# A change to a kernel

A Trainium2 kernel in raw Bass. Each change is traced through the code before it is run; then its result is given, and at the end why.

## The inputs

The reference program's inputs, by name, type and shape:

~~~text
x: float32 [16, 128, 128]
ctx_1024: float32 [16, 128, 128]
L0_attn_gamma1: float32 [128]
L0_attn_beta1: float32 [128]
L0_attn_wq: float32 [128, 16, 8]
L0_attn_wk: float32 [128, 16, 8]
L0_attn_wv: float32 [128, 16, 8]
L0_attn_wo: float32 [16, 8, 128]
L0_attn_w1: float32 [128, 512]
L0_attn_b1: float32 [512]
L0_attn_w2: float32 [512, 128]
L0_attn_b2: float32 [128]
L0_xattn_q_w: float32 [128, 128]
L0_xattn_q_b: float32 [128]
L0_xattn_kv_w: float32 [256, 128]
L0_xattn_kv_b: float32 [256]
L0_xattn_qn_w: float32 [8]
L0_xattn_qn_b: float32 [8]
L0_xattn_kn_w: float32 [8]
L0_xattn_kn_b: float32 [8]
L0_xattn_out_w: float32 [128, 128]
L0_xattn_out_b: float32 [128]
L0_ffn_W1: float32 [8, 128, 512]
L0_ffn_b1: float32 [8, 512]
L0_ffn_W2: float32 [8, 512, 128]
L0_ffn_b2: float32 [8, 128]
~~~

## The kernel

This version passes the check below. Parts that the changes do not touch are left out, as marked.

~~~python
from contextlib import ExitStack
import numpy as np
import concourse.bass as bass
from concourse import mybir
F32 = mybir.dt.float32
BF16 = mybir.dt.bfloat16
I32 = mybir.dt.int32
U32 = mybir.dt.uint32
ALU = mybir.AluOpType
ACT = mybir.ActivationFunctionType
AX = mybir.AxisListType
P = 128
B = 16
H = 16
HD = 8
GB = 4
G = B // GB
W = GB * P
NTOK = B * P
NF = 4
# ... lines 21 to 26 left out
TERMS_K = (0, 0, 0, 1, 1, 2)
TERMS_Q = (0, 1, 2, 0, 1, 0)
KROWS = HD * len(TERMS_K)
AHEAD = 3
RING = 4
TILE = 32
HALF = 64
CONSTS = ("ident", "center", "mean8", "same_head", "rotate", "cos", "sin", "lower", "ones", "row0")
def constants():
    i = np.arange(P)
    same = (i[:, None] // HD == i[None, :] // HD).astype(np.float32)
# ... lines 38 to 40 left out
    freq = 1.0 / 10000.0 ** (np.arange(0, HD, 2, dtype=np.float32) / HD)
    ang = np.arange(P, dtype=np.float32)[None, :] * freq[d // 2][:, None]
    scale = HD ** -0.5
# ... lines 44 to 48 left out
    mats = {
        "ident": np.eye(P), "center": (np.eye(P) - same / HD) @ permute,
        "mean8": permute.T @ (same / HD) @ permute, "same_head": same, "rotate": permute.T @ rot @ permute, "cos": np.cos(ang) * scale, "sin": np.sin(ang) * scale,
# ... lines 52 to 54 left out
    small[:, 0:H] = i[:, None] // HD == np.arange(H)[None, :]
# ... lines 56 to 58 left out
def decoder_layer(nc, x, ctx_in, attn_w, w1, w2, col_params, row_params, xw, eW1, eb1, eW2, eb2, consts, ones_row,
                  out):
    packed_scr = [nc.dram_tensor(f"{n}_packed_scratch", (2, len(TERMS_K), P // 2, NTOK), BF16).ap() for n in "kq"]
    sorted_scr = nc.dram_tensor("sorted_scratch", (SLOTS * P, ROW), F32).ap()
    out_rows = out.rearrange("b s e -> (b s) e")
    with ExitStack() as ctx:
        def sb(name, shape, dt=F32):
            return ctx.enter_context(nc.sbuf_tensor(name, shape, dt))
        def sem(name):
            return ctx.enter_context(nc.semaphore(name))
        X = sb("X", [P, NTOK])
        N = sb("N", [P, NTOK])
        LNT = sb("LNT", [P, NTOK])
        QP = sb("QP", [P, NTOK])
        KP = sb("KP", [P, NTOK])
        V = sb("V", [P, NTOK])
        ADD = sb("ADD", [P, NTOK])
        CTX = sb("CTX", [P, NTOK])
        KVS = sb("KVS", [P, B, P + H + 4])
        PART = sb("PART", [P, 2, 3, W], BF16)
        QPK = sb("QPK", [P, H // 2, NTOK], BF16)
# ... lines 80 to 85 stand in the diff
        EXPS = CTX[:, :].rearrange("p (r w) -> p r w", r=4)
        qpk_f = QPK[:, :, :].rearrange("p i t -> p (i t)").bitcast(F32)
        kpk_f = KPK[:, :, :].rearrange("p i t -> p (i t)").bitcast(F32)
        HT = qpk_f[:, 0:4096].rearrange("p (r c w) -> p r c w", r=2, c=NF)
        CTXT = qpk_f[:, 4096:6144]
        X2 = KVS[:, :, 0:ROW]
        XS = kpk_f[:, 0:(SLOTS + 1) * ROW].rearrange("p (s r) -> p s r", s=SLOTS + 1)
        XST = qpk_f[:, 0:SLOTS * P]
        HE = kpk_f[:, (SLOTS + 1) * ROW:(SLOTS + 1) * ROW + 2 * NF * P].rearrange("p (c t) -> p c t", c=2 * NF)
        C = sb("C", [P, len(CONSTS) * P + 64])
        K = {n: C[:, i * P:(i + 1) * P] for i, n in enumerate(CONSTS)}
        head_mask = C[:, len(CONSTS) * P:len(CONSTS) * P + H]
        expert_no = C[:, len(CONSTS) * P + 16:len(CONSTS) * P + 16 + NE]
        token_no = C[:, len(CONSTS) * P + 32:len(CONSTS) * P + 48]
        WA = sb("WA", [P, 4, P])
        WQ, WK, WV, WO = (WA[:, n, :] for n in range(4))
        W1 = sb("W1", [P, NF * P])
        W2 = sb("W2", [P, NF, P])
        XW = sb("XW", [P, 4, P])
        XWT = sb("XWT", [P, 4, P])
        cols = sb("cols", [P, 18])
        GAMMA, BETA, QB, KB, QNW, QNB, KNW, KNB = (cols[:, i:i + 1] for i in range(8))
        QBC, KBC = cols[:, 16:17], cols[:, 17:18]
        B1C = cols[:, 8:12]
        rows = sb("rows", [P, 3, P])
        EB1 = sb("EB1", [P, NE, NF])
        EB2 = LNT[:, NE * P:2 * NE * P].rearrange("p (e d) -> p e d", e=NE)
        EB2P = LNT[:, 0:NE * P].rearrange("p (e d) -> p e d", e=NE)
# ... lines 114 to 117 left out
        RD = sb("RD", [P, B, H])
        M = sb("M", [P, RING, H])
        NEGM = sb("NEGM", [H, RING, P], BF16)
# ... lines 121 to 123 left out
        OH = V[:, 0:P].rearrange("p (b e) -> p b e", e=NE)
        tot = V[:, P:3 * P].rearrange("p (a b e) -> p a b e", a=2, e=NE)
        rank = V[:, 3 * P:4 * P].rearrange("p (b e) -> p b e", e=NE)
# ... lines 127 to 130 left out
        XBS = ADD[:, 0:P]
        RES = ADD[:, P:3 * P].rearrange("p (a e) -> p a e", a=2)
        OUTN = ADD[:, 3 * P:4 * P]
# ... lines 134 to 137 left out
        ps = ctx.enter_context(nc.psum_tensor("ps", [P, 8, W], F32))
        def cs(g):
            return slice(g * W, (g + 1) * W)
        def blk(t, b):
            return t[:, b * P:(b + 1) * P]
        def rows_of(t, g):
# ... lines 144 to 150 stand in the diff
        ld_ctx = sem("ld_ctx")
        ld_xw = sem("ld_xw")
        ld_small = sem("ld_small")
        ld_exp = sem("ld_exp")
        ld_eb2 = sem("ld_eb2")
        ld_ones = sem("ld_ones")
        s_mv = [sem(f"s_mv{n}") for n in range(3)]
        s_lnv = [sem(f"s_lnv{n}") for n in range(3)]
        s_rstd = [sem(f"s_rstd{n}") for n in range(3)]
        s_st = sem("s_st")
        s_norm = [sem(f"s_norm{n}") for n in range(3)]
        s_nT = [sem(f"s_nT{n}") for n in range(3)]
        s_lnT = [sem(f"s_lnT{n}") for n in range(3)]
        s_q = sem("s_q"); s_kv = sem("s_kv")
        s_qp = sem("s_qp"); s_kp = sem("s_kp"); s_v = sem("s_v")
        s_kvs = sem("s_kvs"); s_kvsm = sem("s_kvsm")
        s_num = sem("s_num"); s_rd1 = sem("s_rd1"); s_att = sem("s_att")
        s_attT = sem("s_attT"); s_attTs = sem("s_attTs")
        s_ao = sem("s_ao"); s_add = sem("s_add"); s_2x = sem("s_2x")
        s_f1 = sem("s_f1"); s_g1 = sem("s_g1")
        s_f2 = sem("s_f2"); s_g2 = sem("s_g2"); s_y = sem("s_y")
        s_x1b = sem("s_x1b")
        s_prep = sem("s_prep"); s_xwt = sem("s_xwt")
        s_cT = sem("s_cT"); s_cTs = sem("s_cTs")
        s_kc = sem("s_kc"); s_v2 = sem("s_v2"); s_va1 = sem("s_va1"); s_vaug = sem("s_vaug")
        s_sq = [sem("s_sq_k"), sem("s_sq_q")]
        s_var = [sem("s_var_k"), sem("s_var_q")]
        s_lv = [sem("s_lv_k"), sem("s_lv_q")]
        s_rs = [sem("s_rs_k"), sem("s_rs_q")]
        s_n8 = [sem("s_n8_k"), sem("s_n8_q")]
        s_aff = [sem("s_aff_k"), sem("s_aff_q")]
        s_hi = [sem("s_hi_k"), sem("s_hi_q")]
        s_r1 = [sem("s_r1_k"), sem("s_r1_q")]
        s_mid = [sem("s_mid_k"), sem("s_mid_q")]
        s_lo = [sem("s_lo_k"), sem("s_lo_q")]
        s_scr = [sem("s_scr_k"), sem("s_scr_q")]
        s_pack = [[sem(f"s_pack_k{g}") for g in range(G)], [sem(f"s_pack_q{g}") for g in range(G)]]
        s_qc = sem("s_qc"); s_rot = sem("s_rot"); s_t1 = sem("s_t1"); s_t2 = sem("s_t2"); s_qh = sem("s_qh")
        s_sm = sem("s_sm"); s_max = sem("s_max")
        s_mT = sem("s_mT"); s_negm = sem("s_negm")
        s_mrow = [sem(f"s_mrow{n}") for n in range(RING)]
        s_sc = sem("s_sc"); s_exp = sem("s_exp"); s_pv = sem("s_pv")
        s_otc = sem("s_otc"); s_otT = sem("s_otT")
        s_rd2 = sem("s_rd2"); s_on = sem("s_on")
        s_oT = sem("s_oT"); s_oTs = sem("s_oTs"); s_pr = sem("s_pr"); s_y2 = sem("s_y2"); s_x2 = sem("s_x2")
# ... lines 196 to 204 left out
        s_elv = sem("s_elv"); s_ers = sem("s_ers"); s_outn = sem("s_outn")
        s_tokf = sem("s_tokf"); s_tok = sem("s_tok"); s_out = sem("s_out")
        block = ctx.enter_context(nc.Block())
        @block.sync
        def _(sp):
# ... lines 210 to 249 stand in the diff
        @block.tensor
        def _(pe):
            mm = nc.tensor.matmul
            def transposes(bank, src, g, done, k=GB):
# ... lines 254 to 260 stand in the diff
                    if g >= 2:
# ... lines 262 to 268 stand in the diff
                    pe.wait_ge(s_qp, g - 1)
                mm(ps[:, 2 + g % 2, :], WQ, LNT[:, cs(g)], start=True, stop=True).then_inc(s_q, 1)
                if g >= 2:
                    pe.wait_ge(s_kp, g - 1)
                    pe.wait_ge(s_v, g - 1)
                for i in range(2):
                    for j in range(GB):
# ... lines 276 to 281 stand in the diff
                if g == 0:
                    pe.wait_ge(s_lnT[0], G)
                    pe.wait_ge(s_qp, G)
                if g >= 2:
                    pe.wait_ge(s_kvsm, g - 1)
                for j in range(GB):
                    b = g * GB + j
# ... lines 289 to 306 stand in the diff
                    pe.wait_ge(s_kvsm, G)
                if g >= 2:
                    pe.wait_ge(s_attTs, g - 1)
                transposes(g % 2, KP, g, s_attT)
            for g in range(G):
                pe.wait_ge(s_attTs, g + 1)
                if g >= 2:
                    pe.wait_ge(s_add, g - 1)
# ... lines 315 to 320 stand in the diff
                pe.wait_ge(s_lnT[1], g + 1)
# ... lines 322 to 328 stand in the diff
                    pe.wait_ge(s_add, G)
                if g >= 2:
                    pe.wait_ge(s_g2, g - 1)
                for j in range(GB):
                    o = ps[:, 2 + g % 2, j * P:(j + 1) * P]
                    for c in range(NF):
# ... lines 335 to 340 stand in the diff
            for g in range(G + 1):
                if g < G:
# ... lines 343 to 401 stand in the diff
            def unit(u):
                b, r = divmod(u, 4)
                return b, r % 2, r // 2
            def scores_for_max(u):
                b, par, half = unit(u)
                if u % (4 * GB) == 0:
                    pe.wait_ge(s_pack[0][b // GB], 32)
                    pe.wait_ge(s_pack[1][b // GB], 32)
                if u == 0:
                    pe.wait_ge(s_lnT[2], G)
# ... lines 412 to 414 left out
                for j in range(4):
                    last = mm(ps[:, u % 2, j * P:(j + 1) * P], QPK[HALF * par:HALF * par + KROWS, 4 * half + j, t],
                              KPK[HALF * par:HALF * par + KROWS, 4 * half + j, t], start=True, stop=True)
                last.then_inc(s_sm, 1)
            def max_T(b):
                pe.wait_ge(s_max, 4 * (b + 1))
                if b == 0:
                    pe.wait_ge(s_lv[1], G)
                if b >= 1:
                    pe.wait_ge(s_negm, b)
                nc.tensor.transpose(ps[0:H, 7, 0:P], M[:, b % RING, :], K["ident"]).then_inc(s_mT, 1)
            def scores(u):
                b, par, half = unit(u)
                if u % 4 == 0:
                    pe.wait_ge(s_mrow[b % RING], 16 * (b // RING + 1))
                if u == 0:
                    pe.wait_ge(ld_ones, 32)
                    pe.wait_ge(s_n8[1], G)
# ... lines 433 to 436 left out
                for j in range(4):
                    last = mm(ps[:, 2 + u % 2, j * P:(j + 1) * P], KPK[HALF * par:HALF * par + KROWS + 1, 4 * half + j, t],
                              QPK[HALF * par:HALF * par + KROWS + 1, 4 * half + j, t], start=True, stop=True)
                last.then_inc(s_sc, 1)
            def times_v(u):
# ... lines 442 to 445 left out
                if u == 0:
                    pe.wait_ge(s_vaug, G)
                for j in range(4):
                    c = (b * H + 2 * (4 * half + j) + par) * (HD + 1)
                    last = mm(ps[TILE * (u % 4):TILE * (u % 4 + 1), 5 + b % 2, j * P:(j + 1) * P], VA[:, c:c + TILE],
                              EXPS[:, u % 4, j * P:(j + 1) * P], start=True, stop=True)
                last.then_inc(s_pv, 1)
            def results_T(b):
# ... lines 454 to 462 left out
                for j in range(4):
                    last = nc.tensor.transpose(ps[:, 4, j * P:(j + 1) * P], OT[:, b % 2, j * P:(j + 1) * P], K["ident"])
# ... lines 465 to 499 left out
            pe.wait_ge(s_negm, B)
            oh = OH[:, :, :].rearrange("p b e -> p (b e)")
            mm(ps[:, 7, 0:P], K["lower"], oh, start=True, stop=True)
            mm(ps[:, 7, P:2 * P], K["ones"], oh, start=True, stop=True).then_inc(s_rank, 1)
            pe.wait_ge(s_xs, 16)
            pe.wait_ge(s_max, 4 * B)
            for n in range((SLOTS + 3) // 4):
# ... lines 507 to 509 left out
                for j in range(k):
                    last = nc.tensor.transpose(ps[:, n % 2, j * P:(j + 1) * P], XS[:, 1 + 4 * n + j, 0:P], K["ident"])
# ... lines 512 to 517 left out
            for h in range(NE):
                with pe.Fori(reg[h], reg[h + 1]) as t:
                    for c in range(2 * NF):
                        e = (h + c // NF) % NE
                        last = mm(ps[:, c // 2, (c % 2) * P:(c % 2 + 1) * P], EW1[:, e, (c % NF) * P:(c % NF + 1) * P],
# ... lines 523 to 526 left out
                    for c in range(2 * NF):
                        e = (h + c // NF) % NE
                        if c % 2 == 0:
                            pe.wait_ge(s_ha if c < NF else s_hb, t * 2 + c % NF // 2 + 1)
                        last = mm(ps[:, 4, 0:P], HE[:, c, :], EW2[:, e, c % NF, :], start=(c == 0), stop=(c == 2 * NF - 1))
                    last.then_inc(s_ye, 1)
        @block.scalar
        def _(act):
            A = nc.scalar.activation
            def inv_std(n, g, eps):
                act.wait_ge(s_mv[n], g + 1)
                b = slice(g * GB, (g + 1) * GB)
                A(lnv[:, n, b], mv[:, n, b, 1], ACT.Ln, bias=eps).then_inc(s_lnv[n], 1)
                act.wait_ge(s_lnv[n], g + 1)
                A(rstd[:, n, b], lnv[:, n, b], ACT.Exp, scale=-0.5).then_inc(s_rstd[n], 1)
            nc.scalar.preload_act_table_set(LN_EXP)
            for g in range(G):
                inv_std(0, g, 1e-6)
            def affine_T(n):
# ... lines 546 to 562 stand in the diff
                        act.wait_ge(s_f1, NF * g + c + 1)
                        if g >= 2 and c == 0:
                            act.wait_ge(s_f2, g - 1)
                        A(HT[:, g % 2, c, :], ps[:, 4 + c, :], ACT.Gelu, bias=B1C[:, c:c + 1]).then_inc(s_g1, 1)
# ... lines 567 to 604 stand in the diff
                act.wait_ge(s_nT[2], g + 1)
                nc.scalar.copy(LNT[:, cs(g)], ps[:, g % 2, :]).then_inc(s_lnT[2], 1)
            for g in range(G):
# ... lines 608 to 619 stand in the diff
                act.wait_ge(s_oT, g + 1)
                nc.scalar.copy(QP[:, cs(g)], ps[:, 4, :]).then_inc(s_oTs, 1)
            def inv_std_x2(g):
                act.wait_ge(s_y2, g + 1)
                b = slice(g * GB, (g + 1) * GB)
                A(lnv[:, 3, b], mv[:, 3, b, 1], ACT.Ln, bias=1e-5).then_inc(s_elv, 1)
                act.wait_ge(s_elv, g + 1)
                A(rstd[:, 3, b], lnv[:, 3, b], ACT.Exp, scale=-0.5).then_inc(s_ers, 1)
            for u in range(4 * B):
# ... lines 629 to 632 left out
                A(EXPS[:, u % 4, :], ps[:, 2 + u % 2, :], ACT.Exp).then_inc(s_exp, 1)
# ... lines 634 to 641 left out
            for n in range((SLOTS + 3) // 4):
                act.wait_ge(s_xsT, n + 1)
                k = min(4, SLOTS - 4 * n)
                nc.scalar.copy(XST[:, 4 * n * P:(4 * n + k) * P], ps[:, n % 2, 0:k * P]).then_inc(s_xst, 1)
# ... lines 646 to 649 left out
            def slot_inv_std(t):
                act.wait_ge(s_emv, t + 1)
                A(emv[:, 2:3], emv[:, 1:2], ACT.Ln, bias=1e-5).then_inc(s_elv, 1)
                act.wait_ge(s_elv, t + G + 1)
                A(emv[:, 3:4], emv[:, 2:3], ACT.Exp, scale=-0.5).then_inc(s_ers, 1)
            for h in range(NE):
                with act.Fori(reg[h], reg[h + 1]) as t:
                    for k in range(2):
                        act.wait_ge(s_h, t * 4 + k + 1)
                        for c in (2 * k, 2 * k + 1):
                            last = A(HE[:, c, :], ps[:, k, (c % 2) * P:(c % 2 + 1) * P], ACT.Relu, bias=EB1[:, h, c:c + 1])
# ... lines 661 to 665 left out
        def _(dve):
            ts, tt, stt = nc.vector.tensor_scalar, nc.vector.tensor_tensor, nc.vector.scalar_tensor_tensor
            n_st = [0]
            def mean_var(src, n, g, done):
                for j in range(GB):
                    b = g * GB + j
                    nc.vector.bn_stats(st[:, b, :], src(b)).then_inc(s_st, 1)
                    n_st[0] += 1
                for j in range(GB):
                    b = g * GB + j
                    dve.wait_ge(s_st, n_st[0] - GB + 1 + j)
                    last = nc.vector.bn_aggr(mv[:, n, b, :], st[:, b, :])
                last.then_inc(done, 1)
            def normalise(dst, src, n, g, ready, done):
                dve.wait_ge(ready, g + 1)
                for j in range(GB):
# ... lines 682 to 748 stand in the diff
                tt(QP[:, cs(g)].rearrange("p (b s) -> p b s", b=GB), bank_rows(4 + g % 2),
                   K["sin"][:, None, :].to_broadcast([P, GB, P]), ALU.mult).then_inc(s_t2, 1)
                dve.wait_ge(s_t1, g + 1)
                dve.wait_ge(s_t2, g + 1)
                tt(ADD[:, cs(g)], ADD[:, cs(g)], QP[:, cs(g)], ALU.add).then_inc(s_qh, 1)
            def maxima(u):
# ... lines 755 to 757 left out
                if r == 0 and b >= RING:
                    dve.wait_ge(s_mT, b - RING + 1)
                c = par * 8 + half * 4
                nc.vector.tensor_reduce(M[:, b % RING, c:c + 4], bank_rows(u % 2), AX.X, ALU.max).then_inc(s_max, 1)
# ... lines 762 to 766 left out
            def attention_rows(b):
                dve.wait_ge(s_otT, b + 1)
                o = ps[:, 4, :].rearrange("p (h d) -> p h d", h=H)
                nc.vector.reciprocal(RD[:, b, :], o[:, :, HD]).then_inc(s_rd2, 1)
                dve.wait_ge(s_rd2, b + 1)
                tt(blk(KP, b).rearrange("p (h d) -> p h d", d=HD), o[:, :, 0:HD],
                   RD[:, b, :][:, :, None].to_broadcast([P, H, HD]), ALU.mult).then_inc(s_on, 1)
            def add_x1(g):
                dve.wait_ge(s_pr, g + 1)
                dve.wait_ge(s_x1b, g + 1)
                tt(N[:, cs(g)], ps[:, 4, :], X[:, cs(g)], ALU.add).then_inc(s_y, 1)
                dve.wait_ge(s_y, G + g + 1)
                mean_var(lambda b: blk(N, b), 3, g, s_y2)
            def normalise_x2(g):
                if g == 0:
                    dve.wait_ge(s_x2id, 1)
                normalise(lambda b: X2[:, b, 0:P], lambda b: blk(N, b), 3, g, s_ers, s_x2)
# ... lines 784 to 809 left out
            step(tt(SUM, X2[:, :, 0], X2[:, :, 1], ALU.add))
# ... lines 811 to 826 left out
            for d in (1, 2, 4, 8):
                nc.vector.tensor_copy(tot[:, 1 - a, 0:d, :], tot[:, a, 0:d, :])
                step(tt(tot[:, 1 - a, d:B, :], tot[:, a, d:B, :], tot[:, a, 0:B - d, :], ALU.add))
                a = 1 - a
            step(ts(cnt[:, 0, :], tot[:, a, B - 1, :], P - 1.0, None, ALU.add))
            step(nc.vector.tensor_copy(cnti[:, 0, 0:NE], cnt[:, 0, :]))
            step(ts(cnti[:, 0, 0:NE], cnti[:, 0, 0:NE], 7, None, ALU.arith_shift_right))
            step(nc.vector.tensor_copy(cnt[:, 0, :], cnti[:, 0, 0:NE]))
            step(ts(cnt[:, 0, :], cnt[:, 0, :], 1.0, None, ALU.max))
# ... lines 836 to 838 left out
            for d in (1, 2, 4):
                nc.vector.tensor_copy(cnt[:, 3 - c, 0:d], cnt[:, c, 0:d])
                step(tt(cnt[:, 3 - c, d:NE], cnt[:, c, d:NE], cnt[:, c, 0:NE - d], ALU.add))
# ... lines 842 to 844 left out
            step(ts(starts[:, 1, :], starts[:, 0, :], float(P), None, ALU.mult))
            step(tt(rank[:, :, :], ps[:, 7, 0:P].rearrange("p (b e) -> p b e", e=NE),
                    starts[:, 1, 0:NE][:, None, :].to_broadcast([P, B, NE]), ALU.add))
            step(tt(rank[:, 1:B, :], rank[:, 1:B, :], tot[:, a, 0:B - 1, :], ALU.add))
            step(tt(rank[:, :, :], rank[:, :, :], OH[:, :, :], ALU.mult))
            step(nc.vector.tensor_reduce(HH, rank[:, :, :], AX.X, ALU.add))
# ... lines 851 to 856 left out
            def slot_norm(t):
                dve.wait_ge(s_ers, t + G + 1)
                dve.wait_ge(s_out, t * 16 + 16)
                ts(OUTN[:, :], RES[:, 0, :], emv[:, 0:1], emv[:, 3:4], ALU.subtract, ALU.mult).then_inc(s_outn, 1)
            for h in range(NE):
                with dve.Fori(reg[h], reg[h + 1]) as t:
                    for k in range(2):
                        dve.wait_ge(s_h, t * 4 + k + 3)
                        for c in (2 * k, 2 * k + 1):
                            last = ts(HE[:, NF + c, :], ps[:, 2 + k, (c % 2) * P:(c % 2 + 1) * P], EB1[:, (h + 1) % NE, c:c + 1], 0.0, ALU.add, ALU.max)
# ... lines 867 to 871 left out
                    stt(out=RES[:, 0, :], in0=ps[:, 4, 0:P], scalar=0.5, in1=XBS[:, :], op0=ALU.mult, op1=ALU.add).then_inc(s_res, 1)
# ... lines 873 to 879 left out
        def _(pool):
            ts, tt = nc.gpsimd.tensor_scalar, nc.gpsimd.tensor_tensor
            nc.gpsimd.memset(VA[:, :], 1.0).then_inc(s_va1, 1)
            nc.gpsimd.memset(fill[:, 0:P], 0.0).then_inc(s_fillm, 1)
            nc.gpsimd.memset(fill[:, P:ROW], NO_TOKEN).then_inc(s_fillm, 1)
# ... lines 885 to 902 stand in the diff
            for g in range(G):
                pool.wait_ge(s_n8[1], g + 1)
                ts(V[:, cs(g)], V[:, cs(g)], QNW, QNB, ALU.mult, ALU.add).then_inc(s_aff[1], 1)
                pool.wait_ge(s_aff[1], g + 1)
                tt(rows_of(ADD, g), rows_of(V, g), K["cos"][:, None, :].to_broadcast([P, GB, P]), ALU.mult).then_inc(s_t1, 1)
            for g in range(G):
                low(1, g, ADD, KP)
            pool.wait_ge(s_att, G)
            pool.wait_ge(s_num, G)
            nc.gpsimd.tensor_copy(X2[:, :, P:ROW], token_no[:, :, None].to_broadcast([P, B, ROW - P])).then_inc(s_x2id, 1)
            pool.wait_ge(ld_eb2, 16)
            pool.wait_ge(s_qc, G)
            tt(EB2P[:, 0:NE - 1, :], EB2[:, 0:NE - 1, :], EB2[:, 1:NE, :], ALU.add)
            tt(EB2P[:, NE - 1, :], EB2[:, NE - 1, :], EB2[:, 0, :], ALU.add).then_inc(s_eb2, 1)
            pool.wait_ge(s_eb2, 1)
            ts(EB2P[:, :, :], EB2P[:, :, :], 0.5, 1.0, ALU.mult, ALU.mult).then_inc(s_eb2, 1)
# ... lines 919 to 929 left out
            last_row = pool.to_reg(NTOK - 1)
# ... lines 931 to 939 left out
            for h in range(NE):
                with pool.Fori(reg[h], reg[h + 1]) as t:
                    pool.wait_ge(s_res, t + 1)
                    tt(XBS[:, :], XS[:, bass.ds(t + 1, 1), 0:P].rearrange("p a e -> p (a e)"), EB2P[:, h, :], ALU.add).then_inc(s_xb, 1)
# ... lines 944 to 948 left out
def kernel(**inputs):
# ... lines 950 to 959 left out
    def per_unit(v):
        return _np.moveaxis(v.reshape(v.shape[:-1] + (NF, P)), -1, 0)
# ... lines 962 to 990 left out
~~~

## The check

Each version is built for the chip and then run in the instruction-level simulator with its race detector on. The run must end, and the outputs must be finite and agree with the reference within bounds. A version can fail by a data race, a semaphore race, a deadlock, NaN or inf, wrong values, a read of memory that it has not written, or a refusal by the build. The simulator fills memory that was never written with NaN and refuses most reads of bytes that still belong to an earlier tile. The race detector takes semaphore waits and drains, with what follows from them, as order. Queue order serves between TensorE's matmuls and transposes, except in the row-tile case below; on another engine it does not order a compute instruction's write after an earlier compute instruction's read, whatever the distance. It also counts as data races, when nothing orders them, two engines on one PSUM bank and 32-partition quadrant, reads included; two matmuls from different row tiles of one tiling mode into one bank and quadrant; and two Pool instructions in which different Q7 cores both read or both write the same 16 partitions, the cores being counted from each operand's start partition. A wait on an engine's compute instruction covers its earlier compute instructions. Most reads of SBUF or PSUM bytes last written under another tensor's name are refused, padding included.

## Change 1, to the kernel above

~~~diff
--- before.py
+++ after.py
@@ -80,6 +80,11 @@
         KPK = sb("KPK", [P, H // 2, NTOK], BF16)
         EW1 = sb("EW1", [P, NE, NF * P])
         EW2 = sb("EW2", [P, NE, NF, P])
+        ew1_f = EW1[:, :, :].rearrange("p e f -> p (e f)")
+        ew2_f = EW2[:, :, :, :].rearrange("p e c d -> p (e c d)")
+        KN = ew1_f[:, 0:NTOK]
+        KQ = ew1_f[:, NTOK:2 * NTOK]
+        KS = ew2_f[:, 0:NTOK]
         VA = sb("VA", [P, B * H * (HD + 1) + TILE])
         VAUG = VA[:, 0:B * H * (HD + 1)].rearrange("p (b h d) -> p b h d", b=B, h=H)
         OT = V[:, 0:2 * W].rearrange("p (r w) -> p r w", r=2)
@@ -144,7 +149,13 @@
             return t[:, cs(g)].rearrange("p (b e) -> p b e", b=GB)
         def bank_rows(bank):
             return ps[:, bank, :].rearrange("p (b e) -> p b e", b=GB)
+        def head_bank(t, g):
+            return 2 + g % 2 if t else (6 if g < G - 1 else 0)
+        def var_bank(t, g):
+            return 6 + g % 2 if t else (7 if g < G - 1 else 1)
+        SQ = (KQ, QP); RS = (KS, KP); NORMED = (KN, V)
         ld_x = [sem(f"ld_x{g}") for g in range(G)]
+        ld_mats = sem("ld_mats")
         ld_const = sem("ld_const")
         ld_attn = sem("ld_attn"); ld_ffn = sem("ld_ffn")
         ld_rows = sem("ld_rows")
@@ -210,40 +221,47 @@
             xv = x.rearrange("b s e -> s b e")
             for g in range(G):
                 sp.dma_start(rows_of(X, g), xv[:, g * GB:(g + 1) * GB, :]).then_inc(ld_x[g], 16)
-            sp.dma_start(C[:, :], consts).then_inc(ld_const, 16)
+                if g == 0:
+                    sp.dma_start(C[:, 0:2 * P], consts[:, 0:2 * P]).then_inc(ld_mats, 16)
             sp.dma_start(cols[:, 0:12], col_params).then_inc(ld_small, 16)
+            sp.dma_start(CTX[:, :].rearrange("p (b e) -> p b e", b=B), ctx_in.rearrange("b s e -> s b e")).then_inc(ld_ctx, 16)
             sp.dma_start(WA[:, :, :], attn_w.rearrange("n e f -> e n f")).then_inc(ld_attn, 16)
+            sp.dma_start(XW[:, :, :], xw.rearrange("n o i -> o n i")).then_inc(ld_xw, 16)
+            sp.dma_start(C[:, 2 * P:], consts[:, 2 * P:]).then_inc(ld_const, 16)
+            sp.dma_start(rows[:, :, :], row_params[None, :, :].to_broadcast([P, 3, P])).then_inc(ld_rows, 16)
             sp.dma_start(W1[:, :], w1).then_inc(ld_ffn, 16)
             sp.dma_start(W2[:, :, :], w2.rearrange("(c p) e -> p c e", p=P)).then_inc(ld_ffn, 16)
-            sp.dma_start(rows[:, :, :], row_params[None, :, :].to_broadcast([P, 3, P])).then_inc(ld_rows, 16)
-            sp.dma_start(CTX[:, :].rearrange("p (b e) -> p b e", b=B), ctx_in.rearrange("b s e -> s b e")).then_inc(ld_ctx, 16)
-            sp.dma_start(XW[:, :, :], xw.rearrange("n o i -> o n i")).then_inc(ld_xw, 16)
+            for r in (KROWS, HALF + KROWS):
+                sp.dma_start(KPK[r:r + 1, :, :], ones_row).then_inc(ld_ones, 16)
+            def write_parts(t, g):
+                for n in range(3):
+                    sp.wait_ge((s_hi, s_mid, s_lo)[n][t], g + 1)
+                    for m in [m for m, part in enumerate((TERMS_K, TERMS_Q)[t]) if part == n]:
+                        sp.dma_start(packed_scr[t][:, m, :, cs(g)], PART[:, g % 2, n, :]).then_inc(s_scr[t], 16)
+            def read_packed(t, g):
+                sp.wait_ge(s_scr[t], 16 * len(TERMS_K) * (g + 1))
+                for r in range(2):
+                    sp.dma_start((KPK, QPK)[t][HALF * r:HALF * r + KROWS, :, cs(g)],
+                                 packed_scr[t][r].rearrange("m (d i) s -> (m d) i s", d=HD)[:, :, cs(g)]).then_inc(s_pack[t][g], 16)
+            for g in range(G + 1):
+                if g < G:
+                    write_parts(0, g)
+                if g >= 1:
+                    read_packed(0, g - 1)
+            sp.wait_ge(s_n8[0], G)
             sp.dma_start(EB1[:, :, :], eb1).then_inc(ld_exp, 16)
             sp.dma_start(EW1[:, :, :], eW1.rearrange("e d f -> d e f")).then_inc(ld_exp, 16)
             sp.dma_start(EW2[:, :, :, :], eW2.rearrange("e (c p) d -> p e c d", p=P)).then_inc(ld_exp, 16)
-            for r in (KROWS, HALF + KROWS):
-                sp.dma_start(KPK[r:r + 1, :, :], ones_row).then_inc(ld_ones, 16)
-            for t, (pack, terms) in enumerate(((KPK, TERMS_K), (QPK, TERMS_Q))):
-                scr = packed_scr[t]
-                for g in range(G):
-                    for n in range(3):
-                        sp.wait_ge((s_hi, s_mid, s_lo)[n][t], g + 1)
-                        for m in [m for m, part in enumerate(terms) if part == n]:
-                            sp.dma_start(scr[:, m, :, cs(g)], PART[:, g % 2, n, :]).then_inc(s_scr[t], 16)
-                    sp.wait_ge(s_scr[t], 16 * len(terms) * (g + 1))
-                    if t == 1 and g == 0:
-                        sp.wait_ge(s_kc, G)
-                        sp.wait_ge(s_v2, G)
-                        sp.wait_ge(s_f2, G)
-                    for r in range(2):
-                        sp.dma_start(pack[HALF * r:HALF * r + KROWS, :, cs(g)],
-                                     scr[r].rearrange("m (d i) s -> (m d) i s", d=HD)[:, :, cs(g)]).then_inc(s_pack[t][g], 16)
+            sp.wait_ge(s_kc, G)
+            sp.wait_ge(s_v2, G)
+            sp.wait_ge(s_f2, G)
+            for g in range(G + 1):
+                if g < G:
+                    write_parts(1, g)
+                if g >= 1:
+                    read_packed(1, g - 1)
             sp.wait_ge(s_qc, G)
             sp.dma_start(EB2, eb2[None, :, :].to_broadcast([P, NE, P])).then_inc(ld_eb2, 16)
-            for b in range(B):
-                sp.wait_ge(s_negm, b + 1)
-                sp.dma_start(QPK[KROWS:HALF + KROWS + 1:HALF, :, b * P:(b + 1) * P],
-                             NEGM[:, b % RING, :]).then_inc(s_mrow[b % RING], 16)
             sp.wait_ge(s_sort, 16 * B)
             sp.wait_ge(s_sc, 4 * B)
             sp.dma_start(XS[:, 1:SLOTS + 1, :], sorted_scr.rearrange("(s p) r -> p s r", p=P)).then_inc(s_xs, 16)
@@ -254,7 +272,7 @@
                 for j in range(k):
                     last = nc.tensor.transpose(ps[:, bank, j * P:(j + 1) * P], blk(src, g * GB + j), K["ident"])
                 last.then_inc(done, 1)
-            pe.wait_ge(ld_const, 16)
+            pe.wait_ge(ld_mats, 16)
             def norm_T(n):
                 for g in range(G):
                     pe.wait_ge(s_norm[n], g + 1)
@@ -262,7 +280,35 @@
                         pe.wait_ge(s_lnT[n], g - 1)
                     transposes(g % 2, N, g, s_nT[n])
             norm_T(0)
+            pe.wait_ge(ld_ctx, 16)
+            for g in range(G):
+                if g >= 2:
+                    pe.wait_ge(s_cTs, g - 1)
+                transposes(4 + g % 2, CTX, g, s_cT)
+            pe.wait_ge(ld_xw, 16)
+            pe.wait_ge(ld_small, 16)
+            for n, right in enumerate((K["center"], K["center"], K["ident"], K["ident"])):
+                mm(ps[:, 7, n * P:(n + 1) * P], XW[:, n, :], right, start=True, stop=True)
+            mm(ps[:, 6, 0:1], K["center"], QB, start=True, stop=True)
+            mm(ps[:, 6, 1:2], K["center"], KB, start=True, stop=True).then_inc(s_prep, 1)
+            def keys(g):
+                pe.wait_ge(s_cTs, g + 1)
+                if 1 <= g < G - 1:
+                    pe.wait_ge(s_n8[0], g)
+                    pe.wait_ge(s_lv[0], g)
+                mm(ps[:, head_bank(0, g), :], XWT[:, 1, :], CTXT[:, cs(g)], start=True, stop=True).then_inc(s_kc, 1)
+                for j in range(GB):
+                    last = mm(ps[:, var_bank(0, g), j * P:(j + 1) * P], blk(CTXT, g * GB + j), XWT[:, 2, :],
+                              start=True, stop=True)
+                last.then_inc(s_v2, 1)
+            def variances(t, g):
+                pe.wait_ge(s_sq[t], g + 1)
+                if t == 0:
+                    pe.wait_ge(s_vaug, g + 1)
+                mm(ps[:, var_bank(t, g), :], K["mean8"], SQ[t][:, cs(g)], start=True, stop=True).then_inc(s_var[t], 1)
             pe.wait_ge(ld_attn, 16)
+            pe.wait_ge(s_cTs, G)
+            pe.wait_ge(s_xwt, 2)
             for g in range(G):
                 pe.wait_ge(s_lnT[0], g + 1)
                 if g >= 2:
@@ -276,6 +322,7 @@
                         last = mm(ps[:, 4 + 2 * (g % 2) + i, j * P:(j + 1) * P],
                                   blk(LNT, g * GB + j), (WK, WV)[i], start=True, stop=True)
                     last.then_inc(s_kv, 1)
+            pe.wait_ge(ld_const, 16)
             for g in range(G):
                 pe.wait_ge(s_kp, g + 1)
                 pe.wait_ge(s_v, g + 1)
@@ -289,18 +336,25 @@
                     mm(ps[:, g % 2, j * P:(j + 1) * P], blk(KP, b), blk(V, b), start=True, stop=True)
                     last = mm(ps[:, 2 + g % 2, j:j + 1], blk(KP, b), K["ones"][:, 0:1], start=True, stop=True)
                 last.then_inc(s_kvs, 1)
-            for g in range(G):
-                pe.wait_ge(s_kvsm, g + 1)
                 if g == 0:
                     pe.wait_ge(s_kp, G)
                     pe.wait_ge(s_v, G)
-                if g >= 2:
-                    pe.wait_ge(s_att, g - 1)
+                    keys(0)
+                if g == 2:
+                    variances(0, 0)
+            for g in range(G):
+                pe.wait_ge(s_kvsm, g + 1)
+                if g >= 1:
+                    pe.wait_ge(s_att, g)
                 for j in range(GB):
                     b = g * GB + j
-                    last = mm(ps[:, 4 + 2 * (g % 2) + j // 2, (j % 2) * 2 * P:(j % 2) * 2 * P + P + H],
+                    last = mm(ps[:, 4 + j // 2, (j % 2) * 2 * P:(j % 2) * 2 * P + P + H],
                               blk(QP, b), KVS[:, b, 0:P + H], start=True, stop=True)
                 last.then_inc(s_num, 1)
+                if g == 0:
+                    keys(1)
+                if g == 2:
+                    variances(0, 1)
             for g in range(G):
                 pe.wait_ge(s_att, g + 1)
                 if g == 0:
@@ -315,6 +369,10 @@
                 for j in range(GB):
                     last = mm(ps[:, 2 + g % 2, j * P:(j + 1) * P], blk(QP, g * GB + j), WO, start=True, stop=True)
                 last.then_inc(s_ao, 1)
+                if g == 0:
+                    keys(2)
+                if g == 2:
+                    variances(0, 2)
             pe.wait_ge(s_attTs, G)
             norm_T(1)
             def ffn1(g):
@@ -322,7 +380,12 @@
                 for c in range(NF):
                     if g >= 1:
                         pe.wait_ge(s_g1, NF * (g - 1) + c + 1)
+                    elif c == 2:
+                        pe.wait_ge(s_n8[0], G - 1)
+                        pe.wait_ge(s_lv[0], G - 1)
                     mm(ps[:, 4 + c, :], W1[:, c * P:(c + 1) * P], LNT[:, cs(g)], start=True, stop=True).then_inc(s_f1, 1)
+                    if g == 0 and c == 0:
+                        variances(0, G - 1)
             def ffn2(g):
                 pe.wait_ge(s_g1, NF * (g + 1))
                 if g == 0:
@@ -335,6 +398,8 @@
                         mm(o, HT[:, g % 2, c, j * P:(j + 1) * P], W2[:, c, :], start=(c == 0), stop=False)
                     last = mm(o, K["row0"], rows[:, 0, :], start=False, stop=True)
                 last.then_inc(s_f2, 1)
+            pe.wait_ge(s_lnT[1], G)
+            keys(G - 1)
             pe.wait_ge(s_att, G)
             pe.wait_ge(ld_ffn, 32)
             pe.wait_ge(ld_rows, 16)
@@ -343,59 +408,23 @@
                     ffn1(g)
                 if g >= 1:
                     ffn2(g - 1)
-            pe.wait_ge(ld_xw, 16)
-            pe.wait_ge(ld_small, 16)
-            pe.wait_ge(s_g1, NF * G)
-            for n, right in enumerate((K["center"], K["center"], K["ident"], K["ident"])):
-                mm(ps[:, 7, n * P:(n + 1) * P], XW[:, n, :], right, start=True, stop=True)
-            mm(ps[:, 6, 0:1], K["center"], QB, start=True, stop=True)
-            mm(ps[:, 6, 1:2], K["center"], KB, start=True, stop=True).then_inc(s_prep, 1)
-            pe.wait_ge(ld_ctx, 16)
-            pe.wait_ge(s_lnT[1], G)
-            for g in range(G):
-                if g >= 2:
-                    pe.wait_ge(s_cTs, g - 1)
-                transposes(g % 2, CTX, g, s_cT)
-            for g in range(G):
-                pe.wait_ge(s_cTs, g + 1)
+            pe.wait_ge(s_n8[0], G)
+            pe.wait_ge(s_lv[0], G)
+            norm_T(2)
+            for g in range(G):
+                pe.wait_ge(s_lnT[2], g + 1)
                 if g == 0:
                     pe.wait_ge(s_g2, G)
                 if g >= 2:
-                    pe.wait_ge(s_n8[0], g - 1)
-                    pe.wait_ge(s_sq[0], g - 1)
-                if g == 0:
-                    pe.wait_ge(s_xwt, 2)
-                mm(ps[:, 2 + g % 2, :], XWT[:, 1, :], CTXT[:, cs(g)], start=True, stop=True).then_inc(s_kc, 1)
+                    pe.wait_ge(s_n8[1], g - 1)
+                mm(ps[:, 2 + g % 2, :], XWT[:, 0, :], LNT[:, cs(g)], start=True, stop=True).then_inc(s_qc, 1)
                 if g == 0:
                     pe.wait_ge(s_g1, NF * G)
                 if g >= 2:
-                    pe.wait_ge(s_vaug, g - 1)
-                for j in range(GB):
-                    last = mm(ps[:, 4 + g % 2, j * P:(j + 1) * P], blk(CTXT, g * GB + j), XWT[:, 2, :], start=True, stop=True)
-                last.then_inc(s_v2, 1)
-                pe.wait_ge(s_sq[0], g + 1)
-                if g >= 2:
-                    pe.wait_ge(s_lv[0], g - 1)
-                mm(ps[:, 6 + g % 2, :], K["mean8"], QP[:, cs(g)], start=True, stop=True).then_inc(s_var[0], 1)
-            pe.wait_ge(s_cTs, G)
-            norm_T(2)
-            for g in range(G):
-                pe.wait_ge(s_lnT[2], g + 1)
-                if g == 0:
-                    pe.wait_ge(s_n8[0], G)
-                if g >= 2:
-                    pe.wait_ge(s_n8[1], g - 1)
-                mm(ps[:, 2 + g % 2, :], XWT[:, 0, :], LNT[:, cs(g)], start=True, stop=True).then_inc(s_qc, 1)
-                pe.wait_ge(s_sq[1], g + 1)
-                if g == 0:
-                    pe.wait_ge(s_lv[0], G)
-                if g >= 2:
                     pe.wait_ge(s_lv[1], g - 1)
-                mm(ps[:, 6 + g % 2, :], K["mean8"], QP[:, cs(g)], start=True, stop=True).then_inc(s_var[1], 1)
+                variances(1, g)
             for g in range(G):
                 pe.wait_ge(s_aff[1], g + 1)
-                if g == 0:
-                    pe.wait_ge(s_vaug, G)
                 if g >= 2:
                     pe.wait_ge(s_t2, g - 1)
                 mm(ps[:, 4 + g % 2, :], K["rotate"], V[:, cs(g)], start=True, stop=True).then_inc(s_rot, 1)
@@ -546,17 +575,52 @@
                 for g in range(G):
                     act.wait_ge(s_nT[n], g + 1)
                     A(LNT[:, cs(g)], ps[:, g % 2, :], ACT.Identity, bias=BETA, scale=GAMMA).then_inc(s_lnT[n], 1)
+            def square(t, g, done_mm, bias):
+                act.wait_ge(done_mm, g + 1)
+                A(SQ[t][:, cs(g)], ps[:, head_bank(t, g), :], ACT.Square, bias=bias).then_inc(s_sq[t], 1)
+            def head_inv_std(t, g):
+                act.wait_ge(s_var[t], g + 1)
+                A(RS[t][:, cs(g)], ps[:, var_bank(t, g), :], ACT.Ln, bias=1e-6).then_inc(s_lv[t], 1)
+                act.wait_ge(s_lv[t], g + 1)
+                A(RS[t][:, cs(g)], RS[t][:, cs(g)], ACT.Exp, scale=-0.5).then_inc(s_rs[t], 1)
+            def parts(t, g):
+                src, rest = ((KN, KQ), (ADD, KP))[t]
+                act.wait_ge((s_aff[0], s_qh)[t], g + 1)
+                if g >= 2:
+                    act.wait_ge(s_scr[t], 16 * len(TERMS_K) * (g - 1))
+                if t == 1 and g < 2:
+                    act.wait_ge(s_scr[0], 16 * len(TERMS_K) * G)
+                nc.scalar.copy(PART[:, g % 2, 0, :], src[:, cs(g)]).then_inc(s_hi[t], 1)
+                act.wait_ge(s_r1[t], g + 1)
+                nc.scalar.copy(PART[:, g % 2, 1, :], rest[:, cs(g)]).then_inc(s_mid[t], 1)
             act.wait_ge(ld_small, 16)
             affine_T(0)
             for g in range(G):
+                act.wait_ge(s_cT, g + 1)
+                nc.scalar.copy(CTXT[:, cs(g)], ps[:, 4 + g % 2, :]).then_inc(s_cTs, 1)
+            act.wait_ge(s_prep, 1)
+            nc.scalar.copy(XWT[:, :, :].rearrange("p n e -> p (n e)"), ps[:, 7, :]).then_inc(s_xwt, 1)
+            nc.scalar.copy(cols[:, 16:18], ps[:, 6, 0:2]).then_inc(s_xwt, 1)
+            for g in range(G):
                 act.wait_ge(s_kv, 2 * g + 2)
                 nc.scalar.copy(V[:, cs(g)], ps[:, 5 + 2 * (g % 2), :]).then_inc(s_v, 1)
+            act.wait_ge(s_xwt, 2)
+            square(0, 0, s_kc, KBC)
+            head_inv_std(0, 0)
+            square(0, 1, s_kc, KBC)
+            head_inv_std(0, 1)
+            parts(0, 0)
             for g in range(G):
                 act.wait_ge(s_attT, g + 1)
                 nc.scalar.copy(QP[:, cs(g)], ps[:, g % 2, :]).then_inc(s_attTs, 1)
+            square(0, 2, s_kc, KBC)
+            parts(0, 1)
+            head_inv_std(0, 2)
             for g in range(G):
                 inv_std(1, g, 1e-6)
             affine_T(1)
+            square(0, 3, s_kc, KBC)
+            head_inv_std(0, 3)
             for g in range(G + 1):
                 if g < G:
                     for c in range(NF):
@@ -567,38 +631,9 @@
                 if g >= 1:
                     act.wait_ge(s_f2, g)
                     A(LNT[:, cs(g - 1)], ps[:, 2 + (g - 1) % 2, :], ACT.Gelu).then_inc(s_g2, 1)
-            act.wait_ge(s_prep, 1)
-            nc.scalar.copy(XWT[:, :, :].rearrange("p n e -> p (n e)"), ps[:, 7, :]).then_inc(s_xwt, 1)
-            nc.scalar.copy(cols[:, 16:18], ps[:, 6, 0:2]).then_inc(s_xwt, 1)
+                if g < 2:
+                    parts(0, 2 + g)
             nc.scalar.preload_act_table_set(LN_EXP)
-            for g in range(G):
-                act.wait_ge(s_cT, g + 1)
-                nc.scalar.copy(CTXT[:, cs(g)], ps[:, g % 2, :]).then_inc(s_cTs, 1)
-            def square(t, g, done_mm, bias):
-                act.wait_ge(done_mm, g + 1)
-                if t == 1:
-                    act.wait_ge(s_lo[0], g + 1)
-                A(QP[:, cs(g)], ps[:, 2 + g % 2, :], ACT.Square, bias=bias).then_inc(s_sq[t], 1)
-            def head_inv_std(t, g):
-                act.wait_ge(s_var[t], g + 1)
-                A(KP[:, cs(g)], ps[:, 6 + g % 2, :], ACT.Ln, bias=1e-6).then_inc(s_lv[t], 1)
-                act.wait_ge(s_lv[t], g + 1)
-                A(KP[:, cs(g)], KP[:, cs(g)], ACT.Exp, scale=-0.5).then_inc(s_rs[t], 1)
-            def parts(t, g, src, rest):
-                act.wait_ge((s_aff[0], s_qh)[t], g + 1)
-                if g >= 2:
-                    act.wait_ge(s_scr[t], 16 * len(TERMS_K) * (g - 1))
-                if t == 1 and g < 2:
-                    act.wait_ge(s_scr[0], 16 * len(TERMS_K) * G)
-                nc.scalar.copy(PART[:, g % 2, 0, :], src[:, cs(g)]).then_inc(s_hi[t], 1)
-                act.wait_ge(s_r1[t], g + 1)
-                nc.scalar.copy(PART[:, g % 2, 1, :], rest[:, cs(g)]).then_inc(s_mid[t], 1)
-            for g in range(G + 1):
-                if g < G:
-                    square(0, g, s_kc, KBC)
-                    head_inv_std(0, g)
-                if g >= 1:
-                    parts(0, g - 1, V, QP)
             for g in range(G):
                 inv_std(2, g, 1e-5)
             for g in range(G):
@@ -608,12 +643,15 @@
                 square(1, g, s_qc, QBC)
                 head_inv_std(1, g)
             for g in range(G):
-                parts(1, g, ADD, KP)
+                parts(1, g)
             def negate_max(b):
                 act.wait_ge(s_mT, b + 1)
                 if b >= RING:
                     act.wait_ge(s_mrow[b % RING], 16 * (b // RING))
                 A(NEGM[:, b % RING, :], ps[0:H, 7, 0:P], ACT.Copy, scale=-1.0).then_inc(s_negm, 1)
+                act.wait_ge(s_negm, b + 1)
+                act.dma_start(QPK[KROWS:HALF + KROWS + 1:HALF, :, b * P:(b + 1) * P],
+                              NEGM[:, b % RING, :]).then_inc(s_mrow[b % RING], 16)
             for b in range(AHEAD):
                 negate_max(b)
             def copy_oT(g):
@@ -682,67 +720,77 @@
                     b = g * GB + j
                     last = ts(dst(b), src(b), mv[:, n, b, 0:1], rstd[:, n, b:b + 1], ALU.subtract, ALU.mult)
                 last.then_inc(done, 1)
-            for g in range(G):
-                dve.wait_ge(ld_x[g], 16)
-                mean_var(lambda b: blk(X, b), 0, g, s_mv[0])
-            for g in range(G):
-                normalise(lambda b: blk(N, b), lambda b: blk(X, b), 0, g, s_rstd[0], s_norm[0])
+            for g in range(G + 1):
+                if g < G:
+                    dve.wait_ge(ld_x[g], 16)
+                    mean_var(lambda b: blk(X, b), 0, g, s_mv[0])
+                if g >= 1:
+                    normalise(lambda b: blk(N, b), lambda b: blk(X, b), 0, g - 1, s_rstd[0], s_norm[0])
             for g in range(G):
                 dve.wait_ge(s_q, g + 1)
                 ts(QP[:, cs(g)], ps[:, 2 + g % 2, :], 0.0, STAB, ALU.max, ALU.add).then_inc(s_qp, 1)
                 dve.wait_ge(s_kv, 2 * g + 1)
                 ts(KP[:, cs(g)], ps[:, 4 + 2 * (g % 2), :], 0.0, STAB, ALU.max, ALU.add).then_inc(s_kp, 1)
+            def head_norm(t, g, bias):
+                dve.wait_ge(s_rs[t], g + 1)
+                stt(out=NORMED[t][:, cs(g)], in0=ps[:, head_bank(t, g), :], scalar=bias, in1=RS[t][:, cs(g)],
+                    op0=ALU.add, op1=ALU.mult).then_inc(s_n8[t], 1)
+            def values(g):
+                dve.wait_ge(s_v2, g + 1)
+                for j in range(GB):
+                    last = tt(VAUG[:, g * GB + j, :, 0:HD], ps[:, var_bank(0, g), j * P:(j + 1) * P].rearrange("p (h d) -> p h d", d=HD),
+                              rows[:, 1, :].rearrange("p (h d) -> p h d", d=HD), ALU.add)
+                last.then_inc(s_vaug, 1)
             dve.wait_ge(ld_const, 16)
-            for g in range(G):
+            dve.wait_ge(s_va1, 1)
+            dve.wait_ge(ld_rows, 16)
+            dve.wait_ge(s_xwt, 2)
+            for g in range(G):
+                if g == 2:
+                    values(0)
                 dve.wait_ge(s_kvs, g + 1)
                 b = slice(g * GB, (g + 1) * GB)
                 tt(KVS[:, b, 0:P], bank_rows(g % 2), K["same_head"][:, None, :].to_broadcast([P, GB, P]), ALU.mult)
                 tt(KVS[:, b, P:P + H], ps[:, 2 + g % 2, 0:GB][:, :, None].to_broadcast([P, GB, H]),
                    head_mask[:, None, :].to_broadcast([P, GB, H]), ALU.mult).then_inc(s_kvsm, 1)
-            for g in range(G):
+            head_norm(0, 0, KBC)
+            for g in range(G):
+                if g == 2:
+                    values(1)
                 dve.wait_ge(s_num, g + 1)
                 for i in range(2):
-                    o = ps[:, 4 + 2 * (g % 2) + i, :].rearrange("p (b e) -> p b e", b=2)
+                    o = ps[:, 4 + i, :].rearrange("p (b e) -> p b e", b=2)
                     b = slice(g * GB + 2 * i, g * GB + 2 * i + 2)
                     nc.vector.reciprocal(RD[:, b, :], o[:, :, P:P + H]).then_inc(s_rd1, 1)
                 for j in range(GB):
                     b = g * GB + j
                     dve.wait_ge(s_rd1, 2 * g + j // 2 + 1)
-                    o = ps[:, 4 + 2 * (g % 2) + j // 2, (j % 2) * 2 * P:(j % 2) * 2 * P + P]
+                    o = ps[:, 4 + j // 2, (j % 2) * 2 * P:(j % 2) * 2 * P + P]
                     last = tt(blk(KP, b).rearrange("p (h d) -> p h d", d=HD), o.rearrange("p (h d) -> p h d", d=HD),
                               RD[:, b, :][:, :, None].to_broadcast([P, H, HD]), ALU.mult)
                 last.then_inc(s_att, 1)
-            for g in range(G):
+            head_norm(0, 1, KBC)
+            for g in range(G):
+                if g == 2:
+                    values(2)
                 dve.wait_ge(s_ao, g + 1)
                 tt(ADD[:, cs(g)], ps[:, 2 + g % 2, :], X[:, cs(g)], ALU.add).then_inc(s_add, 1)
                 dve.wait_ge(s_add, g + 1)
                 mean_var(lambda b: blk(ADD, b), 1, g, s_mv[1])
             for g in range(G):
                 normalise(lambda b: blk(N, b), lambda b: blk(ADD, b), 1, g, s_rstd[1], s_norm[1])
+            head_norm(0, 2, KBC)
+            values(3)
+            head_norm(0, 3, KBC)
             for g in range(G):
                 dve.wait_ge(s_g2, g + 1)
                 dve.wait_ge(s_2x, g + 1)
                 tt(LNT[:, cs(g)], LNT[:, cs(g)], X[:, cs(g)], ALU.add).then_inc(s_y, 1)
                 dve.wait_ge(s_y, g + 1)
                 mean_var(lambda b: blk(LNT, b), 2, g, s_mv[2])
-            def head_norm(t, g, bias):
-                dve.wait_ge(s_rs[t], g + 1)
-                stt(out=V[:, cs(g)], in0=ps[:, 2 + g % 2, :], scalar=bias, in1=KP[:, cs(g)],
-                    op0=ALU.add, op1=ALU.mult).then_inc(s_n8[t], 1)
-            dve.wait_ge(s_va1, 1)
-            dve.wait_ge(ld_rows, 16)
-            dve.wait_ge(s_xwt, 2)
-            for g in range(G):
-                dve.wait_ge(s_v2, g + 1)
-                for j in range(GB):
-                    last = tt(VAUG[:, g * GB + j, :, 0:HD], ps[:, 4 + g % 2, j * P:(j + 1) * P].rearrange("p (h d) -> p h d", d=HD),
-                              rows[:, 1, :].rearrange("p (h d) -> p h d", d=HD), ALU.add)
-                last.then_inc(s_vaug, 1)
-                head_norm(0, g, KBC)
             for g in range(G):
                 normalise(lambda b: blk(N, b), lambda b: blk(LNT, b), 2, g, s_rstd[2], s_norm[2])
             for g in range(G):
-                dve.wait_ge(s_lo[0], g + 1)
                 head_norm(1, g, QBC)
             for g in range(G):
                 dve.wait_ge(s_rot, g + 1)
@@ -885,18 +933,22 @@
             pool.wait_ge(s_fillm, 2)
             pool.dma_start(sorted_scr.rearrange("(s p) r -> p s r", p=P),
                            fill[:, None, :].to_broadcast([P, SLOTS, ROW])).then_inc(s_out, 16)
-            for g in range(G):
-                pool.wait_ge(s_add, g + 1)
-                tt(X[:, cs(g)], X[:, cs(g)], ADD[:, cs(g)], ALU.add).then_inc(s_2x, 1)
             def low(t, g, src, rest):
                 pool.wait_ge(s_hi[t], g + 1)
                 tt(rest[:, cs(g)], src[:, cs(g)], PART[:, g % 2, 0, :], ALU.subtract).then_inc(s_r1[t], 1)
                 pool.wait_ge(s_mid[t], g + 1)
                 tt(PART[:, g % 2, 2, :], rest[:, cs(g)], PART[:, g % 2, 1, :], ALU.subtract).then_inc(s_lo[t], 1)
-            for g in range(G):
+            def key_parts(g):
                 pool.wait_ge(s_n8[0], g + 1)
-                ts(V[:, cs(g)], V[:, cs(g)], KNW, KNB, ALU.mult, ALU.add).then_inc(s_aff[0], 1)
-                low(0, g, V, QP)
+                ts(KN[:, cs(g)], KN[:, cs(g)], KNW, KNB, ALU.mult, ALU.add).then_inc(s_aff[0], 1)
+                low(0, g, KN, KQ)
+            key_parts(0)
+            key_parts(1)
+            for g in range(G):
+                pool.wait_ge(s_add, g + 1)
+                tt(X[:, cs(g)], X[:, cs(g)], ADD[:, cs(g)], ALU.add).then_inc(s_2x, 1)
+            key_parts(2)
+            key_parts(3)
             for g in range(G):
                 pool.wait_ge(s_norm[2], g + 1)
                 tt(rows_of(X, g), rows_of(N, g), rows[:, 2, :][:, None, :].to_broadcast([P, GB, P]), ALU.add).then_inc(s_x1b, 1)
~~~

### Trace

1. Hunks in order.
 - Views KN and KQ (EW1), KS (EW2).
 - `head_bank`, `var_bank`, tuples SQ/RS/NORMED, and semaphore `ld_mats`.
 - SP queue: consts split at 2P, loads reordered, ones rows moved earlier. `write_parts`/`read_packed` become a skewed loop over G+1 for `s_scr`. EW loads move behind `s_n8[0]`. The NEGM-to-QPK DMA leaves SP.
 - PE: `ld_mats` wait; context transposes to banks 4/5; prep in banks 7/6; `keys`/`variances` interleaved with the attention and FFN loops; numerators confined to banks 4/5; old key block removed.
 - ACT: square/Ln/Exp/parts interleaved; `negate_max` issues the mrow DMA.
 - DVE: first norm skewed; `values` and `head_norm` interleaved.
 - Pool: `key_parts` placed around the `s_2x` loop.

2. Do the views fit? `OH = V[:, 0:P]` viewed as (b e) with B=16 gives NE=8. EW1 and EW2 then hold 8*512 = 4096 floats each, so KN (0..2047), KQ (2048..4095) and KS (0..2047) fit. They are views of the same tensors, so no name changes. KN is written by `head_norm`, KQ by `square`, KS by Ln, each before its first read.

3. Can the EW loads overwrite live keys? SP reaches them after `write_parts(0, 3)`, whose last wait is `s_lo[0]` >= 4. That covers Pool's reads of KN and KQ; `s_hi` and `s_mid` cover ACT's reads. `sp.wait_ge(s_n8[0], G)` covers KS. PE's read of KQ precedes `s_var`, hence `s_rs`, `s_n8` and the rest. The question is answered by those waits.

4. Constants: `ident` and `center` are columns 0:2P, sent on `ld_mats`. PE uses only those until `pe.wait_ge(ld_const, 16)`, then uses `ones` and later `mean8`. Prep also waits `ld_xw` and `ld_small`. All in place.

5. Banks on the early PE path. Context transposes use 4, 5, 4, 5, with `s_cTs` >= 1, 2 for g = 2, 3. Prep fills 7 and 6. The q/kv loop then uses banks 2..7 only after `s_cTs` >= 4 and `s_xwt` >= 2.

6. `keys(0)` writes banks 6 and 7 after `s_kp` >= 4 and `s_v` >= 4, so the old readers are gone. `variances(0,0)` overwrites bank 7 after `s_sq` >= 1 and `s_vaug` >= 1. DVE runs `values(0)` before waiting `s_kvs` >= 3, and needs only `keys(0)`, so there is no cycle. `keys(1)` waits `s_n8[0]` >= 1 and `s_lv[0]` >= 1; DVE gives n8 after the fourth `s_kvsm`, and kvs(3) is already issued by then. Numerators reuse 4/5 with `s_att` >= g.

7. Middle and last: `keys(2)` follows ao(0) and needs n8 = 2, which DVE gives after the numerator loop. `variances(0,2)` needs `values(2)`, placed before DVE's `s_ao` >= 3. `keys(3)` uses banks 0/1 after `s_lnT[1]` >= 4. `variances(0,3)` waits for `s_sq` = 4 and `s_vaug` = 4. ffn1(0) c=2 waits n8 and lv >= 3 before bank 6, and c=3 on bank 7 follows. No cycle appears and no bank is left unguarded.

8. Is there a Pool/ACT cycle? Pool `key_parts(1)` needs hi(1) from ACT `parts(0,1)`, which sits after the attT copies and before anything needing `s_2x`. `parts(0,2)` needs `s_aff[0]` = 3 from `key_parts(2)`, which follows `s_add` = 4. It also needs `s_scr[0]` >= 96. All of these are produced.

9. The skewed SP loop. One group issues len(TERMS_K) = 6 DMAs, each +16 on `s_scr[t]`, 96 in all. The removed code issued group g, then waited 96*(g+1) before group g+1, so every wait named the full count issued. Now:
 - trip g=0: `write_parts(0, 0)`, 6 DMAs, no wait on `s_scr`;
 - trip g=1: `write_parts(0, 1)`, 6 more, gated only by hi, mid and lo >= 2; then `read_packed(0, 0)` waits `s_scr[0]` >= 96 with up to 192 outstanding;
 - middle trip g=2: 18 DMAs issued, wait for 192, up to 288 possible;
 - last trip g=4: no write, wait for 384 of 384, which is exact.

10. Does something else finish group 0 before group 1 is issued? PART slot 1 is written by `parts(0, 1)`; its guard `if g >= 2: act.wait_ge(s_scr[t], ...)` is skipped for g = 1. Pool's `low(0, 1)` waits only on `s_hi` and `s_mid`. SP waits on no `s_scr` in between. Nothing orders the group 0 completions.

11. Does one SP queue give the order? The Trainium skill's page "DMA: Bandwidth & Descriptors" says completion is not FIFO per issuing engine. It also says that two in-flight DMAs sharing a semaphore let the later one's early completions fill the earlier one's count. So the 96 can be made of group 1 increments while a group 0 write is still open. `read_packed(0, 0)` could then read stale scratch.

12. The same count guards ACT: `parts(0, 2)` rewrites PART slot 0 after `s_scr[0]` >= 96, while group 1 increments may count in it. The t=1 loop repeats the pattern.

13. Remaining: the mrow DMA on ACT waits `s_negm` >= b+1, and each ring slot has its own semaphore, with reuse at b=4 waiting 16. QPK's q rows wait `s_kc`, `s_v2` and `s_f2`. The first-norm skew keeps the `s_st` counts. These hold.

14. Ranking: the only fault found is the shared `s_scr`. Its wait for 96 can be met by different sets of increments, and this structure exists on every schedule. The ambiguous wait precedes the DMA that would make the data race, so a semaphore race is the forecast, met at `read_packed(0, 0)`.

Verdict before the run: it fails with a semaphore race (chance of passing: 7 in 100).

### Result

The version failed with a semaphore race.

~~~text
SemaphoreRace: SP (I-86) waits for semaphore $183 s_scr_k >= 96, which can be met by SP (I-68) (incremented it to 16), SP (I-69) (incremented it to 32), SP (I-70) (incremented it to 48), SP (I-72) (incremented it to 64), SP (I-73) (incremented it to 80), SP (I-75) (incremented it to 96) and also by SP (I-77) (incremented it to 112), SP (I-78) (incremented it to 128), SP (I-79) (incremented it to 144), SP (I-81) (incremented it to 160), SP (I-82) (incremented it to 176), SP (I-84) (incremented it to 192): on hardware the wait may pass after either.
~~~

## Trying a fix

Steps 9 to 12 found this. I-86 is `read_packed(0, 0)`'s wait for 96; I-68 to I-75 are group 0's six writes, I-77 to I-84 group 1's. Parity semaphores, continued from keys to queries, separate outstanding groups, also for ACT and t=1, without adding semaphores.

~~~diff
--- before.py
+++ after.py
@@ -195,5 +195,5 @@
         s_mid = [sem("s_mid_k"), sem("s_mid_q")]
         s_lo = [sem("s_lo_k"), sem("s_lo_q")]
-        s_scr = [sem("s_scr_k"), sem("s_scr_q")]
+        s_scr = [sem("s_scr_even"), sem("s_scr_odd")]
         s_pack = [[sem(f"s_pack_k{g}") for g in range(G)], [sem(f"s_pack_q{g}") for g in range(G)]]
         s_qc = sem("s_qc"); s_rot = sem("s_rot"); s_t1 = sem("s_t1"); s_t2 = sem("s_t2"); s_qh = sem("s_qh")
@@ -238,7 +238,7 @@
                     sp.wait_ge((s_hi, s_mid, s_lo)[n][t], g + 1)
                     for m in [m for m, part in enumerate((TERMS_K, TERMS_Q)[t]) if part == n]:
-                        sp.dma_start(packed_scr[t][:, m, :, cs(g)], PART[:, g % 2, n, :]).then_inc(s_scr[t], 16)
+                        sp.dma_start(packed_scr[t][:, m, :, cs(g)], PART[:, g % 2, n, :]).then_inc(s_scr[g % 2], 16)
             def read_packed(t, g):
-                sp.wait_ge(s_scr[t], 16 * len(TERMS_K) * (g + 1))
+                sp.wait_ge(s_scr[g % 2], 16 * len(TERMS_K) * ((t * G + g) // 2 + 1))
                 for r in range(2):
                     sp.dma_start((KPK, QPK)[t][HALF * r:HALF * r + KROWS, :, cs(g)],
@@ -587,8 +587,6 @@
                 src, rest = ((KN, KQ), (ADD, KP))[t]
                 act.wait_ge((s_aff[0], s_qh)[t], g + 1)
-                if g >= 2:
-                    act.wait_ge(s_scr[t], 16 * len(TERMS_K) * (g - 1))
-                if t == 1 and g < 2:
-                    act.wait_ge(s_scr[0], 16 * len(TERMS_K) * G)
+                if t * G + g >= 2:
+                    act.wait_ge(s_scr[g % 2], 16 * len(TERMS_K) * ((t * G + g) // 2))
                 nc.scalar.copy(PART[:, g % 2, 0, :], src[:, cs(g)]).then_inc(s_hi[t], 1)
                 act.wait_ge(s_r1[t], g + 1)
~~~

Each parity receives 96 per group. SP waits for that group before issuing the next of the same parity, so counts 96, 192, 288 and 384 are unambiguous. ACT waits for 96, 192 or 288 before refilling the same PART slot, including at the change to queries. No semaphore is added. The remaining risk is a left-out use of `s_scr`, or a second fault that the first race hid in the rearranged banks or queues. Chance of passing: 84 in 100.

The patched version passed the check.

The pass confirms that one semaphore per parity, counted on from keys to queries, removes the ambiguous waits; the patched version was not run on a chip. It cures the fault and keeps the skewed loop, so no part of the change is given up. At the start of the queries ACT now waits only for the writes from the same PART slot, not for all key writes. No run tested that hunk alone.

## Why change 1 failed

The deciding rule is in the message and in the Trainium skill's "DMA: Bandwidth & Descriptors": completion is not FIFO per issuing engine, and a later DMA on a shared semaphore can fill an earlier one's count. In the passing kernel SP waited for the full 96*(g+1) before it issued the next group. A chip could thus read stale scratch, or rewrite PART while it is still being sent; neither was run.

The trace in hindsight. The forecast was right, and steps 9 to 11 decided it. In step 9, "every wait named the full count issued" holds for SP's waits, of which the step speaks. In the passing kernel ACT's `16 * len(TERMS_K) * (g - 1)` asked for 96 at g=2, when 192 could be issued, and was safe because SP issued group 1 only after it had waited out group 0. Step 12's second place, the same count guarding PART, is real by the code but not named by the message; the patched version waits there on the parity semaphore. Its pass, with the rest left alone, also settles for the simulator the bank, deadlock and EW1/EW2 alias doubts of steps 3 to 8.

To carry over. When a loop that issues DMAs is skewed so that the next group is issued before the wait for the previous one, recount every wait on their shared semaphore, including those on other engines that guard buffer reuse. A count below the total that can be issued identifies a group only where each further increment is ordered after the wait, or after the increments that the wait counts. Where neither holds, one semaphore per in-flight slot separates the groups.
